# A change to a kernel

A Trainium2 kernel in raw Bass. Each change is traced through the code before it is run; then its result is given, and at the end why.

## The inputs

From the reference program:

~~~python
kernel_name = 'mk_vit_tower_d1_tok_img768_r4_1faef9'
~~~

The reference program's inputs, by name, type and shape:

~~~text
x: float32 [64, 12, 224, 224]
L0_tok_channel_weights: float32 [12, 192]
L0_attn_Wq: float32 [192, 192]
L0_attn_bq: float32 [192]
L0_attn_Wk: float32 [192, 192]
L0_attn_bk: float32 [192]
L0_attn_Wv: float32 [192, 192]
L0_attn_bv: float32 [192]
L0_ffn_w_router: float32 [4, 192]
L0_ffn_gamma1: float32 [192]
L0_ffn_beta1: float32 [192]
L0_ffn_w1: float32 [1344, 192]
L0_ffn_b1: float32 [1344]
L0_ffn_w2: float32 [384, 960]
L0_ffn_b2: float32 [384]
~~~

## The kernel

This version passes the check below. Parts that the changes do not touch are left out, as marked.

~~~python
from contextlib import ExitStack
import numpy as np
import concourse.bass as bass
from concourse import mybir
ALU = mybir.AluOpType
ACT = mybir.ActivationFunctionType
AX = mybir.AxisListType
F32 = mybir.dt.float32
F16 = mybir.dt.float16
C, SIDE, PATCH = 12, 224, 16
GRID = SIDE // PATCH
T = GRID * GRID
HT = T // 2
D = 192
DC = D // 2
E = 4
CAP = T // 2
H, DH = 12, 16
HID = 4 * D
F1 = HID + 3 * D
NF = HID // 128
Z = 2 * C + 1
ZS = Z + 1
U = E * ZS
GRP = 8
QUAD = 4
PAIR = 2
TILES = 3
PLANES = PAIR * C // TILES
PP = PLANES * GRID
XROW = PATCH * SIDE
NX = 3
NSTACK = 3
KS = 96
MISC = 4
ONE = 1
W_LOADS = 20
NP = 8
NRES = 4
REPLACED = -1.0
CONST = {}
_at = 0
for _name, _w in (("ident", 128), ("plane", TILES * PAIR * C), ("mask8", 128), ("one13", 128),
                  ("mask4", 4 * 32 + 4 * 5), ("col8", GRP), ("col4", QUAD), ("rep25", 128), ("rep13", 128),
                  ("rep12", 24), ("mask2", 24), ("emask", 2 * E), ("last", U), ("rowsel", GRID), ("half", 16)):
    CONST[_name] = (_at, _w)
    _at += _w
NCONST = _at
def constants():
    c = np.zeros((128, NCONST), np.float32)
    def put(name, a):
        a = np.asarray(a, np.float32)
        at, w = CONST[name]
        c[: a.shape[0], at:at + w] = a.reshape(a.shape[0], w)
    p, q = np.arange(128)[:, None], np.arange(128)[None, :]
    put("ident", p == q)
    plane = np.zeros((PP, TILES, PAIR * C))
    for t in range(TILES):
        for r in range(PP):
            plane[r, t, t * PLANES + r // GRID] = 1
    put("plane", plane)
    put("mask8", p // 16 == q // 16)
    put("one13", (p == q) & (p % 16 == 13))
    j = np.arange(148)[None, :]
    put("mask4", np.where(j < 128, p // 32 == j // 32, p // 32 == (j - 128) // 5))
    put("col8", p // 16 == np.arange(GRP)[None, :])
    put("col4", p // 32 == np.arange(QUAD)[None, :])
    put("rep25", (q % 32 == p)[:Z])
    put("rep13", (q % 16 == p)[:13])
    k = np.arange(24)
    put("rep12", (k[None, :] % 12 == np.arange(12)[:, None]))
    put("mask2", k[None, :] // 12 == k[:, None] // 12)
    d = np.arange(DC)[:, None, None] + DC * np.arange(2)[None, :, None]
    put("emask", d < (D >> (E - 1 - np.arange(E)))[None, None, :])
    put("last", (np.arange(U) % ZS == Z)[None, :])
    put("rowsel", p[:PP] % GRID == np.arange(GRID)[None, :])
    put("half", np.full((128, 16), -0.5))
    return c
PIECES = GRID // 2
ROUNDS = -(-CAP // 8)
AHEAD = 2
FC2 = 6
MIX_LAG = 5
def pooling(dg, m, start, pace, more=True):
    ops = []
    for t in range(TILES):
        for p in range(PIECES):
            slot = start + pace * (PIECES * t + p)
            ops.append((slot, ("pool", dg, m, t, p)))
        ops.append((slot + 1, ("own_row", dg, m, t)))
        if more or TILES * m + t + NX < TILES * GRP // PAIR:
            ops.append((slot + 2, ("fetch", dg, m, t)))
    ops += [(slot + 2.5, ("planes", dg, m)), (slot + 4, ("tok", dg, m))]
    return ops
def routing(dg, at):
    ops = [(at, ("take", dg)), (at + 1, ("norm1_scale", dg)), (at + 3.5, ("norm1", dg)),
           (at + 4.5, ("norm1_turn", dg)), (at + 5.5, ("norm1_key", dg)), (at + 6.5, ("own_image", dg, 0, 0))]
    at += 7.5
    for i in range(GRP):
        if i + 1 < GRP:
            ops.append((at + 1.2 * i, ("own_image", dg, i + 1, 0)))
        ops.append((at + 1.2 * i, ("first_max", dg, i)))
    at += 1.2 * GRP
    ops += [(at, ("shift1", dg)), (at + 1, ("shift1_turn", dg)), (at + 2, ("shift1_key", dg)),
            (at + 3, ("own_image", dg, 0, 1))]
    at += 4
    for i in range(GRP):
        if i + 1 < GRP:
            ops.append((at + i, ("own_image", dg, i + 1, 1)))
        ops.append((at + i, ("first_exp", dg, i)))
        ops.append((at + i + 1.5, ("first_mix", dg, i)))
    for q in range(GRP // QUAD):
        for k, name in enumerate(("stream_sum", "stream", "stream_turn", "stream_norm")):
            ops.append((at + 2 + 4 * q + QUAD - 0.2 + k, (name, dg, q)))
    at += 14
    ops += [(at, ("gate_scale", dg)), (at + 2, ("gate_logits", dg)), (at + 4.5, ("gates", dg)),
            (at + 5.5, ("gate_rows", dg))]
    at += 6.5
    for r in range(ROUNDS):
        ops.append((at + 0.5 * r, ("choose", dg, r)))
    at += 0.5 * ROUNDS
    ops += [(at, ("chosen", dg)), (at + 0.5, ("spread", dg))]
    return ops
def turning(dg, at):
    ops = [(at, ("turn_u", dg, 0)), (at + 0.5, ("turn_u", dg, 1)), (at + 1, ("project", dg, 0))]
    return ops + [(at + 1 + 0.5 * i, ("turn_u", dg, i)) for i in range(2, GRP)]
def in_order(ops):
    return [op for _, op in sorted(ops, key=lambda o: o[0])]
def prologue():
    ops = [("load", 0)]
    front = []
    for m in range(GRP // PAIR):
        front += pooling(0, m, TILES * PIECES * m, 1)
    end = TILES * PIECES * GRP // PAIR + 3
    front += routing(0, end)
    for m in range(AHEAD):
        front += pooling(1, m, end + 10 + TILES * PIECES * m, 1)
    front += turning(0, end + 60)
    return ops + in_order(front) + opening(0, False)
def opening(dg, tail):
    ops = []
    last = GRP - 1
    for i in range(GRP):
        if tail:
            if i == 0:
                ops.append(("mix", dg - 1, last, H // QUAD - 1))
            if i == 1:
                ops += [("norm_turn", dg - 1, last, half) for half in range(2)]
            if i == 2:
                ops.append(("norm_back", dg - 1, last))
            if 2 <= i < 2 + FC2 // 2:
                ops += [("fc2", dg - 1, last, k) for k in range(2 * (i - 2), 2 * (i - 2) + 2)]
        if i == 5:
            ops.append(("gate8", dg))
        if i == 0:
            ops.append(("project", dg, 1))
        ops.append(("hidden", dg, i))
        if i == 1:
            ops.append(("values", dg, 0))
        if 1 <= i < 7:
            ops += [("peak", dg, 0, h) for h in range(2 * (i - 1), 2 * (i - 1) + 2)]
        if i == 4:
            ops.append(("shift", dg, 0, 0))
    ops.append(("shift", dg, 0, 1))
    return ops
RESIDUAL = {(0, 5): 0, (0, 10): 1, (1, 5): 2, (1, 10): 3, (2, 5): 4, (3, 5): 5, (4, 5): 6, (5, 1): 7}
def body(pool_next, with_next):
    ops = []
    front = []
    if with_next:
        pace = 0.8
        for m in range(AHEAD, GRP // PAIR):
            front += pooling(1, m, pace * TILES * PIECES * (m - AHEAD), pace, pool_next)
        front += routing(1, 37)
        front += turning(1, 87)
    if pool_next:
        for m in range(AHEAD):
            front += pooling(2, m, 42 + 1.25 * TILES * PIECES * m, 1.25)
    slots = {s: [] for s in range(H * GRP)}
    for slot, op in sorted(front, key=lambda o: o[0]):
        slots[min(int(np.floor(slot)), H * GRP - 1)].append(op)
    for i in range(GRP):
        fill = [slots[H * i + h] for h in range(H)]
        if i:
            fill[0] = [("shift", 0, i, 1)] + fill[0]
            for half in range(2):
                fill[2 + half] = [("norm_turn", 0, i - 1, half)] + fill[2 + half]
            fill[5] = [("norm_back", 0, i - 1)] + fill[5]
            for k in range(FC2):
                fill[4 + k] = [("fc2", 0, i - 1, k)] + fill[4 + k]
        for h in range(H):
            if (i, h) in RESIDUAL:
                fill[h] = fill[h] + [("residual", 0, RESIDUAL[i, h])]
        if i + 1 < GRP:
            fill[7] = [("shift", 0, i + 1, 0)] + fill[7]
            fill[10] = [("values", 0, i + 1)] + fill[10]
        if i + 2 < GRP:
            fill[1] = [("project", 0, i + 2)] + fill[1]
        for h in range(H):
            if i + 1 < GRP:
                ops.append(("peak", 0, i + 1, h))
            ops.append(("score", 0, i, h))
            ops += fill[h]
            if h in (MIX_LAG, QUAD + MIX_LAG):
                ops.append(("mix", 0, i, h // QUAD - 1))
            if i and h == MIX_LAG - 4:
                ops.append(("mix", 0, i - 1, H // QUAD - 1))
    if with_next:
        return ops + opening(1, True)
    ops.append(("mix", 0, GRP - 1, H // QUAD - 1))
    ops += [("norm_turn", 0, GRP - 1, half) for half in range(2)]
    ops.append(("norm_back", 0, GRP - 1))
    return ops + [("fc2", 0, GRP - 1, k) for k in range(FC2)]
def ring_of(op):
    name, key = op[0], op[1:]
    if name == "first_mix":
        g, i = key
        k = [("uT", (g, i // QUAD))]
        return (k if i % QUAD == 0 else []), []
    if name == "stream_sum":
        return [], [("uT", key)]
    if name == "hidden":
        ks = [("hid", key + (b,)) for b in range(NF // 2)]
        return ks, ks
    if name == "project":
        ks = [("q", key), ("k", key)]
# ... lines 227 to 237 left out
ONE_BANK = {"planes", "tok", "norm1_turn", "norm1_key", "first_max", "shift1_turn", "shift1_key", "first_exp",
            "stream", "stream_turn", "stream_norm", "gate_rows", "chosen", "turn_u", "residual", "values",
            "shift", "norm_turn", "norm_back"}
def plan_ring(ops):
    place, count, closed_at, open_ = {}, [0] * MISC, [-MISC + s for s in range(MISC)], set()
    for n, op in enumerate(ops):
        opens, closes = ring_of(op)
        for key in opens:
# ... lines 246 to 248 left out
            count[slot] += 1
            open_.add(slot)
            if key in closes:
                open_.discard(slot)
# ... lines 253 to 258 left out
LINKS = {"take": 2, "norm1_scale": 2, "norm1": 1, "shift1": 2, "stream": 1, "stream_norm": 2, "gate_logits": 5,
         "gates": 5, "gate_rows": 1, "choose": 2, "spread": 1, "gate8": 5}
def link_count(op):
    if op[0] == "choose" and op[2] == ROUNDS - 1:
        return 4
    return LINKS.get(op[0], 0)
def bass_vit_tower(nc, x, cw, Wq, bq, Wk, bk, Wv, bv, w_router, gamma, beta, w1, b1, w2, b2, consts, out):
    B = x.shape[0]
    NG = B // GRP
# ... lines 268 to 271 left out
    with ctx:
        def sb(name, shape, dt=F32):
            return ctx.enter_context(nc.sbuf_tensor(name, shape, dt))
        def sem(name):
            return ctx.enter_context(nc.semaphore(name))
        cst = sb("cst", [128, NCONST])
        def const(name, rows=128):
            at, w = CONST[name]
            return cst[0:rows, at:at + w]
        ident = const("ident")
        xt = sb("xt", [PP, NX, XROW])
        psums = sb("psums", [PP, 2, TILES, GRID])
        spread_p = sb("spread_p", [PP, TILES, GRID, GRID])
        planesT = sb("planesT", [PAIR * C, T])
        tok_raw = sb("tok_raw", [HT, GRP // PAIR, 96])
        wtok = sb("wtok", [HT, 2, GRP, C])
        tmp = sb("tmp", [HT, 2, GRP, 26])
# ... lines 289 to 311 left out
        UT = sb("UT", [U, GRP, T])
# ... lines 313 to 329 left out
        WR = sb("WR", [128, 148])
        G4 = sb("G4", [128, QUAD, D])
        WI = sb("WI", [2 * C, 48])
        M = sb("M", [U, F1])
        w2T = sb("w2T", [128, NF + 2, D])
        banks = [ctx.enter_context(nc.psum_tensor(f"bank{b}", [128, 512], F32)) for b in range(8)]
# ... lines 336 to 338 left out
        qk_dram = nc.dram_tensor("qk_scratch", (2, 2, 2, 2, DC, T), F16, kind="Internal").ap()
        hflat = hid[:, :, :, :].rearrange("p a b c -> p (a b c)")
        n = 0
        def scratch(rows_, *shape):
            nonlocal n
            w = int(np.prod(shape))
            v = hflat[0:rows_, n:n + w]
            n += w
            if len(shape) == 2:
                v = v.rearrange("p (a b) -> p a b", a=shape[0])
            if len(shape) == 3:
                v = v.rearrange("p (a b c) -> p a b c", a=shape[0], b=shape[1])
            return v
        w1_in = scratch(128, 11, D)
        w2_in = scratch(DC, 4, HID + D)
        w1T = scratch(DC, 2, F1)
        G = scratch(Z, D)
        Gc = scratch(Z, D)
        Vp = scratch(C, D)
        w2_sum = both[0:DC, 0:2 * (HID + D)] \
            .rearrange("p (o f) -> p o f", o=2)
        wa_in = Pb[0:DC, :, :, :].rearrange("p a b c -> p (a b c)")[:, 0:3 * 2 * D].rearrange("p (m o d) -> p m o d", m=3, o=2)
        wa_T = UT[0:DC, :, :].rearrange("p i t -> p (i t)")[:, 0:3 * 2 * D].rearrange("p (m o d) -> p m o d", m=3, o=2)
        early = tmp[0:C, :, :, :].rearrange("p a b c -> p (a b c)")
        cw_in = early[:, 0:D]
        cwc = early[:, D:2 * D]
        mean = sb("mean", [Z, 2])
        cwcT = sb("cwcT", [DC, 2, C])
        QKp = sb("QKp", [DC, 2, 2, 13])
        wr_in = wtok[0:E, :, :, :].rearrange("p a b c -> p (a b c)")
        RT = sb("RT", [DC, 2, E])
        GcT = sb("GcT", [DC, 2, Z])
        gb = sb("gb", [DC, 2, 2])
        GgT = sb("GgT", [DC, 2, ZS])
        L = P1[0:DC, :, :, :].rearrange("p a b c -> p (a b c)")[:, 0:2 * U].rearrange("p (c e z) -> p c e z", c=2, e=E)
        b1_in = M[0:1, :]
        b2_in = oT[0:1, :, :].rearrange("p a b -> p (a b)")[:, 0:3 * D].rearrange("p (a b) -> p a b", a=3)
        A_rep = sb("A_rep", [13, 8, 16])
        S_rep = soft[0:Z, :, :].rearrange("p a b -> p (a b)")[:, 0:148]
        S12 = sb("S12", [C, 24])
        w_in = sem("w_in")
        gp_in = sem("gp_in")
        cst_in = sem("cst_in")
        zeroed = sem("zeroed")
        zeroed_dve = sem("zeroed_dve")
        turn_full, turn_free = sem("turn_full"), sem("turn_free")
        su_dve, su_pe, su_act, su_dma = sem("su_dve"), sem("su_pe"), sem("su_act"), sem("su_dma")
        bias_in = sem("bias_in")
        misc_full = [sem(f"misc_full{s}") for s in range(MISC)]
        misc_free = [sem(f"misc_free{s}") for s in range(MISC)]
        peak_full = [sem(f"peak_full{s}") for s in range(2)]
        peak_free = [sem(f"peak_free{s}") for s in range(2)]
        score_full = [sem(f"score_full{s}") for s in range(2)]
        score_free = [sem(f"score_free{s}") for s in range(2)]
        mixed = sem("mixed")
        x_in = [sem(f"x_in{s}") for s in range(NX)]
        pooled, masked = sem("pooled"), sem("masked")
        planes_out = sem("planes_out")
        tokens_out = sem("tokens_out")
        dve_pow, gp_pow = sem("dve_pow"), sem("gp_pow")
        a_ready, aT_ready, tT_ready = sem("a_ready"), sem("aT_ready"), sem("tT_ready")
        tm_ready = sem("tm_ready")
        max1 = sem("max1")
        x_ready = sem("x_ready")
        P1_ready = sem("P1_ready")
        uT_ready = sem("uT_ready")
        z_ready, zT_ready = sem("z_ready"), sem("zT_ready")
        gates_in, gates_exp = sem("gates_in"), sem("gates_exp")
        prob_ready, sel_rows, sel_ready = sem("prob_ready"), sem("sel_rows"), sem("sel_ready")
        u_ready = sem("u_ready")
        UT_ready = sem("UT_ready")
        hid_ready = sem("hid_ready")
        resid_ready = sem("resid_ready")
        hi_ready, lo_ready = sem("hi_ready"), sem("lo_ready")
        qk_out = sem("qk_out")
        stack_in = [sem(f"stack_in{s}") for s in range(NSTACK)]
        vals_ready = sem("vals_ready")
        peaks_ready = sem("peaks_ready")
        shift_ready = sem("shift_ready")
        shift_in = [sem(f"shift_in{s}") for s in range(2)]
        oT_ready = sem("oT_ready")
        rden_ready, on_ready, onT_ready = sem("rden_ready"), sem("on_ready"), sem("onT_ready")
        gated, fin_ready = sem("gated"), sem("fin_ready")
        out_done = [sem(f"out_done{s}") for s in range(2)]
        link = sem("link")
        waited = sem("waited")
        block = ctx.enter_context(nc.Block())
        class At:
            def __init__(self, section, g):
                self.section, self.g = section, g
                self.place, self.per = rings[section]
                before = {"pro": [], "loop": ["pro"], "pen": ["pro"], "last": ["pro", "pen"]}[section]
                self.turns = {"pro": 0, "loop": g, "pen": NG - 2, "last": NG - 2}[section]
                self.base = [sum(rings[s][1][k] for s in before) for k in range(MISC)]
                self.loop_per = rings["loop"][1]
                self.link_base = sum(links[s] for s in before)
                self.links = 0
            def uses(self, key):
                slot, k = self.place[key]
                return slot, self.turns * self.loop_per[slot] + self.base[slot] + k
            def link_at(self, k):
                return self.turns * links["loop"] + self.link_base + self.links + k
        def run(eng, steps):
            def walk(section, g):
                at = At(section, g)
                for op in sections[section]:
                    if op[0] in steps:
                        steps[op[0]](at, g + op[1], *op[1:])
                    at.links += link_count(op)
            walk("pro", 0)
            with eng.Fori(0, NG - 2) as g:
                walk("loop", g)
            walk("pen", NG - 2)
            walk("last", NG - 1)
        def settled(eng):
            eng.sem_inc(waited, 1)
# ... lines 455 to 462 left out
        for c in range(2):
            for f0 in range(0, 11, 4):
                fs = range(f0, min(f0 + 4, 11))
                end = min(128 * (fs[-1] + 1), F1)
                turns.append(([(w1_in[0:min(128, F1 - 128 * f), f, DC * c:DC * c + DC], 128 * (f - f0),
                                min(128, F1 - 128 * f), DC) for f in fs], w1T[:, c, 128 * f0:end]))
        for f0 in range(0, NF, 2):
            turns.append(([(w2_sum[:, o, 128 * f:128 * f + 128], D * (f - f0) + DC * o, DC, 128)
# ... lines 471 to 477 left out
        NT = len(turns)
        @block.sync
        def _(sp):
# ... lines 481 to 520 left out
            def shift(at, G_, dg, i, part):
                n_ = G_ * GRP + i
                sp.wait_ge(shift_ready, 2 * n_ + part + 1)
                sp.dma_start(qs[KS:KS + 1, i % NSTACK, 6 * part:6 * part + 6, :],
                             shiftT[:, part, :]).then_inc(shift_in[part], 16)
            def fc2(at, G_, dg, i, k):
                if k == FC2 - 1:
                    n_ = G_ * GRP + i
                    sp.wait_ge(fin_ready, n_ + 1 + ONE)
                    sp.dma_start(out[bass.ds(n_, 1)].rearrange("a (h p) d -> p (a h) d", p=HT),
                                 fin[:, i % 2, :, :]).then_inc(out_done[i % 2], 16)
            run(sp, {"project": project, "shift": shift, "fc2": fc2})
            for s in range(2):
                sp.wait_ge(out_done[s], 16 * B // 2 + ONE)
        @block.tensor
        def _(pe):
# ... lines 537 to 597 left out
            def ring(at, *key):
                slot, k = at.uses(key)
                pe.wait_ge(misc_free[slot], k)
                return misc_ps[slot], misc_full[slot]
            def planes(at, G_, dg, m):
                ps, full = ring(at, "planes", (dg, m))
                pe.wait_ge(masked, 4 * G_ + m + 1)
                for t in range(TILES):
                    mm = pe.matmul(ps[0:PAIR * C, 0:T],
                                   const("plane", PP)[:, PAIR * C * t:PAIR * C * t + PAIR * C],
                                   spread_p[:, t, :, :].rearrange("p a b -> p (a b)"),
                                   start=(t == 0), stop=(t == TILES - 1))
                mm.then_inc(full, 1)
            def tok(at, G_, dg, m):
                ps, full = ring(at, "tok", (dg, m))
                pe.wait_ge(planes_out, 4 * G_ + m + 1)
                for h in range(2):
                    mm = pe.matmul(ps[0:HT, 48 * h:48 * h + 48], planesT[:, HT * h:HT * h + HT], WI[:, :],
                                   start=True, stop=True)
                mm.then_inc(full, 1)
            def turn_x(at, key, ready, n_):
                ps, full = ring(at, *key)
                pe.wait_ge(ready, n_)
                for h in range(2):
                    mm = pe.transpose(ps[:, HT * h:HT * h + HT], x_tok[:, h, :, :], ident[0:HT, 0:HT])
                mm.then_inc(full, 1)
            def norm1_turn(at, G_, dg):
                turn_x(at, ("norm1_turn", (dg,)), a_ready, G_ + 1)
            def norm1_key(at, G_, dg):
                ps, full = ring(at, "norm1_key", (dg,))
                pe.wait_ge(aT_ready, 2 * G_ + 1)
                pe.matmul(ps[:, 0:T], Abd[:, 0, :], aT[:, :], start=True, stop=True).then_inc(full, 1)
            def first_max(at, G_, dg, i):
                ps, full = ring(at, "first_max", (dg, i))
                pe.wait_ge(tm_ready, 2 * GRP * G_ + i + 1)
                for h in range(2):
                    mm = pe.matmul(ps[0:HT, T * h:T * h + T], tm[:, i % 2, HT * h:HT * h + HT], aT[:, :],
                                   start=True, stop=True)
                mm.then_inc(full, 1)
            def shift1_turn(at, G_, dg):
                turn_x(at, ("shift1_turn", (dg,)), x_ready, G_ + 1)
            def shift1_key(at, G_, dg):
                ps, full = ring(at, "shift1_key", (dg,))
                pe.wait_ge(aT_ready, 2 * G_ + 2)
                pe.matmul(ps[:, 0:T], Abd[:, 1, :], xT[:, :], start=True, stop=True).then_inc(full, 1)
            def first_exp(at, G_, dg, i):
                ps, full = ring(at, "first_exp", (dg, i))
                pe.wait_ge(tm_ready, 2 * GRP * G_ + GRP + i + 1)
                for h in range(2):
                    mm = pe.matmul(ps[0:HT, T * h:T * h + T], aT[:, HT * h:HT * h + HT], tm[:, i % 2, :],
                                   start=True, stop=True)
                mm.then_inc(full, 1)
# ... lines 650 to 660 left out
            def stream(at, G_, dg, q):
                ps, full = ring(at, "stream", (dg, q))
                pe.wait_ge(uT_ready, 2 * G_ + q + 1)
                for h in range(2):
                    mm = pe.transpose(ps[0:HT, 128 * h:128 * h + 128], uT[:, HT * h:HT * h + HT], ident)
                mm.then_inc(full, 1)
            def stream_turn(at, G_, dg, q):
                ps, full = ring(at, "stream_turn", (dg, q))
                pe.wait_ge(z_ready, 2 * G_ + q + 1)
                for h in range(2):
                    mm = pe.transpose(ps[:, HT * h:HT * h + HT], z_tok[:, h, QUAD * q:QUAD * q + QUAD, :],
                                      ident[0:HT, 0:HT])
                mm.then_inc(full, 1)
            def stream_norm(at, G_, dg, q):
                ps, full = ring(at, "stream_norm", (dg, q))
                pe.wait_ge(zT_ready, 2 * G_ + q + 1)
                for h in range(2):
                    mm = pe.matmul(ps[0:HT, 148 * h:148 * h + 148], zT[:, q, HT * h:HT * h + HT], WR[:, :],
                                   start=True, stop=True)
                mm.then_inc(full, 1)
            def gate_rows(at, G_, dg):
                ps, full = ring(at, "gate_rows", (dg,))
                pe.wait_ge(prob_ready, G_ + 1)
                for h in range(2):
                    mm = pe.transpose(ps[0:GRP * E, HT * h:HT * h + HT], prob[:, h, :], ident[0:HT, 0:HT])
                mm.then_inc(full, 1)
            def chosen(at, G_, dg):
                ps, full = ring(at, "chosen", (dg,))
                pe.wait_ge(sel_rows, G_ + 1)
                settled(pe)
                for h in range(2):
                    mm = pe.transpose(ps[0:HT, 32 * h:32 * h + 32], rows[:, HT * h:HT * h + HT],
                                      ident[0:32, 0:32])
                mm.then_inc(full, 1)
            def turn_u(at, G_, dg, i):
                ps, full = ring(at, "turn_u", (dg, i))
                pe.wait_ge(u_ready, G_ + 1)
                for h in range(2):
                    mm = pe.transpose(ps[0:U, HT * h:HT * h + HT],
                                      u_tok[:, GRP * h + i, :, :], ident[0:HT, 0:HT])
                mm.then_inc(full, 1)
            def residual(at, G_, dg, i):
                ps, full = ring(at, "residual", (dg, i))
                for h in range(2):
                    mm = pe.matmul(ps[0:HT, D * h:D * h + D], zT[:, i // QUAD, HT * h:HT * h + HT],
                                   G4[:, i % QUAD, :], start=True, stop=True)
                mm.then_inc(full, 1)
# ... lines 708 to 725 left out
            def values(at, G_, dg, i):
                ps, full = ring(at, "values", (dg, i))
                for h in range(2):
                    mm = pe.matmul(ps[0:HT, D * h:D * h + D], UT[:, i, HT * h:HT * h + HT],
                                   M[:, HID + 2 * D:F1], start=True, stop=True)
                mm.then_inc(full, 1)
# ... lines 732 to 741 left out
            def shift(at, G_, dg, i, part):
                ps, full = ring(at, "shift", (dg, i, part))
                pe.wait_ge(peaks_ready, 2 * (GRP * G_ + i) + part + 1)
                for q in range(2):
                    mm = pe.transpose(ps[0:6, HT * q:HT * q + HT], peaks[:, part, q, :], ident[0:HT, 0:HT])
                mm.then_inc(full, 1)
# ... lines 748 to 770 left out
            def norm_turn(at, G_, dg, i, half):
                ps, full = ring(at, "norm_turn", (dg, i, half))
                pe.wait_ge(oT_ready, 3 * (GRP * G_ + i + 1))
                for c in range(3):
                    mm = pe.transpose(ps[0:HT, 128 * c:128 * c + 128], oT[:, c, HT * half:HT * half + HT], ident)
                mm.then_inc(full, 1)
# ... lines 777 to 784 left out
            def fc2(at, G_, dg, i, k):
# ... lines 786 to 796 left out
                if k == FC2 - 1:
                    mm.then_inc(misc_full[slot], 1)
            run(pe, {"planes": planes, "tok": tok, "norm1_turn": norm1_turn, "norm1_key": norm1_key,
                     "first_max": first_max, "shift1_turn": shift1_turn, "shift1_key": shift1_key,
                     "first_exp": first_exp, "first_mix": first_mix, "stream": stream,
# ... lines 802 to 806 left out
        def _(act):
# ... lines 808 to 823 left out
            def ring(at, *key):
                slot, k = at.uses(key)
                act.wait_ge(misc_full[slot], k + 1)
                return misc_ps[slot], misc_free[slot]
            def load_tile(G_, t):
                first_plane = (G_ * (GRP // PAIR) + t // TILES) * PAIR * C + (t % TILES) * PLANES
                act.dma_start(xt[:, t % NX, :],
                              x.rearrange("b c (i k) w -> (b c i) (k w)", k=PATCH)
                              [bass.ds(first_plane * GRID, PP), :]).then_inc(x_in[t % NX], 16)
            def load(at, G_, dg):
                for t in range(NX):
                    load_tile(G_, t)
            def fetch(at, G_, dg, m, t):
                n_ = TILES * m + t
                act.wait_ge(pooled, 12 * G_ + n_ + 1)
                over, n_ = divmod(n_ + NX, TILES * GRP // PAIR)
                load_tile(G_ + over, n_)
            def planes(at, G_, dg, m):
                ps, free = ring(at, "planes", (dg, m))
                evac(planesT[:, :], ps[0:PAIR * C, 0:T], free, planes_out, 4 * G_ + m + 1)
            def evac(dst, src, free, ready, n_):
                act.copy(dst, src).then_inc(ready, 1)
                act.wait_ge(ready, n_)
                act.sem_inc(free, 1)
            def norm1_turn(at, G_, dg):
                ps, free = ring(at, "norm1_turn", (dg,))
                evac(aT[:, :], ps[:, 0:T], free, aT_ready, 2 * G_ + 1)
            def norm1_key(at, G_, dg):
                ps, free = ring(at, "norm1_key", (dg,))
                evac(tT[:, :], ps[:, 0:T], free, tT_ready, 2 * G_ + 1)
            def shift1_turn(at, G_, dg):
                ps, free = ring(at, "shift1_turn", (dg,))
                evac(xT[:, :], ps[:, 0:T], free, aT_ready, 2 * G_ + 2)
            def shift1_key(at, G_, dg):
                ps, free = ring(at, "shift1_key", (dg,))
                act.wait_ge(tm_ready, 2 * GRP * G_ + GRP)
                evac(tT[:, :], ps[:, 0:T], free, tT_ready, 2 * G_ + 2)
            def first_exp(at, G_, dg, i):
                ps, free = ring(at, "first_exp", (dg, i))
                act.activation(P1[:, i % 2, :, :].rearrange("p a b -> p (a b)"), ps[0:HT, 0:2 * T], ACT.Exp,
                               scale=float(D) ** -0.5).then_inc(P1_ready, 1)
                act.wait_ge(P1_ready, GRP * G_ + i + 1)
                act.sem_inc(free, 1)
            def stream_sum(at, G_, dg, q):
                ps, free = ring(at, "uT", (dg, q))
                evac(uT[:, :], ps[:, 0:T], free, uT_ready, 2 * G_ + q + 1)
            def stream_turn(at, G_, dg, q):
                ps, free = ring(at, "stream_turn", (dg, q))
                evac(zT[:, q, :], ps[:, 0:T], free, zT_ready, 2 * G_ + q + 1)
            def gate_exp(at, G_, dg):
                act.wait_ge(gates_in, G_ + 1)
                act.activation(soft[:, 1, :], soft[:, 0, :], ACT.Exp).then_inc(gates_exp, 1)
# ... lines 876 to 884 left out
            def values(at, G_, dg, i):
                ps, free = ring(at, "values", (dg, i))
                evac(vals[:, i % 2, :, :, 0:DH], ps[0:HT, 0:2 * D].rearrange("p (a h d) -> p a h d", a=2, d=DH),
                     free, vals_ready, GRP * G_ + i + 1)
            def turn_u(at, G_, dg, i):
                ps, free = ring(at, "turn_u", (dg, i))
                evac(UT[:, i, :], ps[0:U, 0:T], free, UT_ready, GRP * G_ + i + 1)
            def hidden(at, G_, dg, i):
                for b in range(NF // 2):
                    ps, free = ring(at, "hid", (dg, i, b))
                    act.activation(hid[:, i, 2 * b:2 * b + 2, :].rearrange("p a b -> p (a b)"),
                                   ps[:, 0:2 * T], ACT.Gelu).then_inc(free, 1)
# ... lines 897 to 904 left out
            def shift(at, G_, dg, i, part):
                n_ = GRP * G_ + i
                ps, free = ring(at, "shift", (dg, i, part))
                act.wait_ge(shift_in[part], 16 * n_ + ONE)
                evac(shiftT[:, part, :], ps[0:6, 0:T], free, shift_ready, 2 * n_ + part + 1)
            def score(at, G_, dg, i, h):
                s = h % 2
                n_ = GRP * G_ + i
                act.wait_ge(score_full[s], 6 * n_ + h // 2 + 1)
                act.activation(Pb[:, (H * i + h) % NP, :, :].rearrange("p a b -> p (a b)"), score_ps[s][0:HT, 0:2 * T],
                               ACT.Exp, scale=float(DH) ** -0.5).then_inc(score_free[s], 1)
            def mix(at, G_, dg, i, c):
                n_ = 3 * (GRP * G_ + i) + c
                slot, k = at.uses(("O", (dg, i, c)))
                act.wait_ge(mixed, QUAD * (n_ + 1))
                act.sem_inc(misc_full[slot], 1)
                act.wait_ge(on_ready, 2 * (GRP * G_ + i) + ONE)
                evac(oT[:, c, :], misc_ps[slot][:, 0:T], misc_free[slot], oT_ready, n_ + 1)
            def norm_back(at, G_, dg, i):
                n_ = GRP * G_ + i
                ps, free = ring(at, "norm_back", (dg, i))
                act.wait_ge(gated, n_ + ONE)
                evac(onT[0:DC, :, :].rearrange("p a b -> p (a b)"), ps[0:DC, 0:2 * T], free, onT_ready, n_ + 1)
            run(act, {"load": load, "fetch": fetch, "planes": planes, "norm1_turn": norm1_turn,
                      "norm1_key": norm1_key, "shift1_turn": shift1_turn, "shift1_key": shift1_key,
                      "first_exp": first_exp, "stream_sum": stream_sum, "stream_turn": stream_turn,
# ... lines 931 to 934 left out
        def _(dve):
# ... lines 936 to 949 left out
            def done(ins):
                nonlocal k
                k += 1
                ins.then_inc(zeroed_dve, 1)
                dve.wait_ge(zeroed_dve, k)
            done(dve.tensor_reduce(mean[0:C, 0:1], cw_in[:, :], AX.X, ALU.add))
            done(dve.tensor_scalar(mean[0:C, 1:2], mean[0:C, 0:1], 1.0 / D, None, ALU.mult))
            dve.tensor_scalar(cwc[:, :], cw_in[:, :], mean[0:C, 1:2], None, ALU.subtract).then_inc(su_dve, 1)
            dve.tensor_tensor(w2_sum, w2_in[:, 0:2, :], w2_in[:, 2:4, :], ALU.add).then_inc(su_dve, 1)
            dve.tensor_tensor(b2_in[:, 2, :], b2_in[:, 0, :], b2_in[:, 1, :], ALU.add).then_inc(su_dve, 1)
            dve.memset(peaks[:, :, :, :], 0.0).then_inc(su_dve, 1)
            dve.wait_ge(su_dma, 16)
            done(dve.tensor_reduce(mean[:, 0:1], G, AX.X, ALU.add))
            done(dve.tensor_scalar(mean[:, 1:2], mean[:, 0:1], 1.0 / D, None, ALU.mult))
            dve.tensor_scalar(Gc, G, mean[:, 1:2], None, ALU.subtract).then_inc(su_dve, 1)
            dve.wait_ge(su_pe, 5)
            dve.tensor_copy(A_rep[:, :, 0:13], banks[2][0:13, 0:13].unsqueeze(1).broadcast_to([13, 8, 13]))
            dve.tensor_scalar(S_rep[:, 0:128].rearrange("p (a b) -> p a b", a=4)[:, :, 0:Z],
                              banks[3][0:Z, 0:Z].unsqueeze(1).broadcast_to([Z, 4, Z]), 1.0 / D, None, ALU.mult)
            dve.tensor_scalar(S12[:, :].rearrange("p (a b) -> p a b", a=2),
                              banks[3][0:C, 0:C].unsqueeze(1).broadcast_to([C, 2, C]), 1.0 / D, None, ALU.mult)
            dve.tensor_copy(S_rep[:, 128:148].rearrange("p (a b) -> p a b", a=4)[:, :, 0:E],
                            banks[0][0:Z, 64:64 + E].unsqueeze(1).broadcast_to([Z, 4, E]))
            dve.tensor_copy(S_rep[:, 128:148].rearrange("p (a b) -> p a b", a=4)[:, :, E:E + 1],
                            mean[:, 1:2].unsqueeze(1).broadcast_to([Z, 4, 1])).then_inc(su_dve, 1)
            dve.wait_ge(turn_free, NT)
            for c in range(2):
                dve.tensor_scalar(GgT[:, c, 0:Z], GcT[:, c, :], gb[:, 0, c:c + 1], None, ALU.mult)
                done(dve.tensor_copy(GgT[:, c, Z:ZS], gb[:, 1, c:c + 1]))
                last = dve.tensor_tensor(L[:, c, :, :], GgT[:, c, :].unsqueeze(1).broadcast_to([DC, E, ZS]),
                                         const("emask", DC)[:, E * c:E * c + E].unsqueeze(2)
                                         .broadcast_to([DC, E, ZS]), ALU.mult)
            last.then_inc(su_dve, 1)
            dve.wait_ge(su_pe, 9)
            done(dve.tensor_tensor(Abd[:, 0, :], banks[1][:, 0:128], const("mask8"), ALU.mult))
            dve.tensor_tensor(Abd[:, 1, :], Abd[:, 0, :], const("one13"), ALU.add)
            dve.tensor_tensor(WR[:, :], banks[2][:, 128:276], const("mask4"), ALU.mult)
            for j in range(QUAD):
                dve.tensor_scalar(G4[:, j, :], banks[3][:, 128:128 + D], const("col4")[:, j:j + 1], None,
                                  ALU.mult)
            dve.tensor_tensor(WI[:, 0:24], banks[0][0:24, 128:152], const("mask2", 24), ALU.mult)
            dve.tensor_copy(WI[:, 24:48], ident[0:24, 0:24]).then_inc(su_dve, 1)
            def ring(at, *key):
                slot, k_ = at.uses(key)
                dve.wait_ge(misc_full[slot], k_ + 1)
                return misc_ps[slot], misc_free[slot]
            state = [0]
            def chain(at, ins):
                state[0] += 1
                ins.then_inc(link, 1)
                dve.wait_ge(link, at.link_at(state[0]))
            def linked(op, count):
                assert state[0] == count, (op, state[0])
                state[0] = 0
            def pool(at, G_, dg, m, t, p):
                n_ = TILES * m + t
                if p == 0:
                    dve.wait_ge(x_in[n_ % NX], 16 * (TILES * (GRP // PAIR) // NX * G_ + n_ // NX + 1))
                    dve.wait_ge(masked, 4 * G_ + max(m - 1, 0))
                v = xt[:, n_ % NX, :].rearrange("p (k j w) -> p j k w", k=PATCH, w=PATCH)
                last = dve.tensor_reduce(psums[:, m % 2, t, 2 * p:2 * p + 2], v[:, 2 * p:2 * p + 2, :, :],
                                         AX.XY, ALU.add)
                if p == PIECES - 1:
                    last.then_inc(pooled, 1)
            def tok(at, G_, dg, m):
                ps, free = ring(at, "tok", (dg, m))
                dve.tensor_copy(tok_raw[:, m, :], ps[0:HT, 0:96]).then_inc(free, 1)
            def take(at, G_, dg):
                slot, k_ = at.uses(("tok", (dg, GRP // PAIR - 1)))
                dve.wait_ge(misc_free[slot], k_ + 1)
                v = tok_raw[:, :, :].rearrange("p m (h w x) -> p m h w x", h=2, w=2)
                chain(at, dve.tensor_copy(wtok[:, :, :, :].rearrange("p h (m b) c -> p m h (b c)", b=PAIR),
                                          v[:, :, :, 0, :]))
                for h in range(2):
                    last = dve.tensor_copy(z_tok[:, h, :, 0:C].rearrange("p (m b) c -> p m b c", b=PAIR),
                                           v[:, :, h, 1, :].rearrange("p m (b c) -> p m b c", b=PAIR))
                chain(at, last)
                linked("take", 2)
            def norm1_scale(at, G_, dg):
                t12 = tmp[:, :, :, 0:C].rearrange("p h i c -> p (h i) c")
                chain(at, dve.tensor_tensor(t12, z_tok[:, :, :, 0:C].rearrange("p h i c -> p (h i) c"),
                                            wtok[:, :, :, :].rearrange("p h i c -> p (h i) c"), ALU.mult))
                chain(at, dve.tensor_reduce(var[:, 0, :], t12, AX.X, ALU.add))
                dve.tensor_scalar(var[:, 1, :], var[:, 0, :], 1e-5, None, ALU.add).then_inc(dve_pow, 1)
                linked("norm1_scale", 2)
            def norm1(at, G_, dg):
                dve.wait_ge(gp_pow, 3 * G_ + 1)
                chain(at, dve.tensor_tensor(
                    a_tok[:, :, :, 0:C].rearrange("p h i c -> p (h i) c"),
                    z_tok[:, :, :, 0:C].rearrange("p h i c -> p (h i) c"),
                    var[:, 2, :].unsqueeze(2).broadcast_to([HT, 2 * GRP, C]), ALU.mult))
                dve.tensor_copy(x_tok[:, :, :, :], a_tok[:, :, :, 0:16]).then_inc(a_ready, 1)
                linked("norm1", 1)
            def first_max(at, G_, dg, i):
                ps, free = ring(at, "first_max", (dg, i))
                dve.tensor_reduce(nm1[:, :, i], ps[0:HT, 0:2 * T].rearrange("p (h k) -> p h k", h=2),
                                  AX.X, ALU.max, negate=True).then_inc(free, 1)
            def shift1(at, G_, dg):
                slot, k_ = at.uses(("first_max", (dg, GRP - 1)))
                dve.wait_ge(misc_free[slot], k_ + 1)
                dve.wait_ge(a_ready, G_ + 1)
                chain(at, dve.tensor_copy(x_tok[:, :, :, 13], nm1[:, :, :]))
                chain(at, dve.tensor_copy(x_tok[:, :, :, 12], a_tok[:, :, :, 12]))
                dve.sem_inc(x_ready, 1)
                linked("shift1", 2)
            def stream(at, G_, dg, q):
                i = QUAD * q
                ps, free = ring(at, "stream", (dg, q))
                v = ps[0:HT, 0:256].rearrange("p (h i c) -> p h i c", h=2, i=QUAD)
                chain(at, dve.reciprocal(urec[:, :, :], v[:, :, :, 12]))
                for h in range(2):
                    last = dve.tensor_tensor(z_tok[:, h, i:i + QUAD, C:Z], v[:, h, :, 0:13],
                                             urec[:, h, :].unsqueeze(2).broadcast_to([HT, QUAD, 13]), ALU.mult)
                last.then_inc(z_ready, 1)
                dve.wait_ge(z_ready, 2 * G_ + q + 1)
                dve.sem_inc(free, 1)
                linked("stream", 1)
            def stream_norm(at, G_, dg, q):
# ... lines 1068 to 1075 left out
                chain(at, dve.tensor_reduce(var[:, 3, :].rearrange("p (h i) -> p h i", h=2)[:, :, i:i + QUAD],
                                            tmp[:, :, i:i + QUAD, 0:Z], AX.X, ALU.add))
                for h in range(2):
                    last = dve.tensor_copy(lg[:, h, i:i + QUAD, :],
# ... lines 1080 to 1085 left out
            def wide(a):
                return a.unsqueeze(2).broadcast_to([HT, 2 * GRP, E])
            s0, s1, s2 = (soft[:, k_, :].rearrange("p (n e) -> p n e", e=E) for k_ in range(3))
            def gate_scale(at, G_, dg):
                dve.tensor_scalar(var[:, 1, :], var[:, 3, :], 1e-5, None, ALU.add).then_inc(dve_pow, 1)
            def gate_logits(at, G_, dg):
                lgv = lg[:, :, :, :].rearrange("p h i e -> p (h i) e")
# ... lines 1093 to 1099 left out
                chain(at, dve.tensor_tensor(var[:, 5, :], var[:, 4, :], var[:, 3, :], ALU.mult))
                dve.tensor_scalar(var[:, 1, :], var[:, 5, :], 1e-6, None, ALU.add).then_inc(dve_pow, 1)
                linked("gate_logits", 5)
            def gates(at, G_, dg):
                dve.wait_ge(gp_pow, 3 * G_ + 3)
                chain(at, dve.tensor_tensor(var[:, 7, :], var[:, 6, :], var[:, 2, :], ALU.mult))
                chain(at, dve.tensor_scalar(var[:, 5, :], var[:, 6, :], 1.0, None, ALU.add))
                dve.wait_ge(gates_exp, G_ + 1)
                chain(at, dve.tensor_reduce(red[:, 1, :], s1, AX.X, ALU.add))
                chain(at, dve.reciprocal(red[:, 2, :], red[:, 1, :]))
                pr = prob[:, :, :].rearrange("p h (i e) -> p (h i) e", e=E)
                chain(at, dve.tensor_tensor(pr, s1, wide(red[:, 2, :]), ALU.mult))
                dve.sem_inc(prob_ready, 1)
                linked("gates", 5)
            def gate_rows(at, G_, dg):
                ps, free = ring(at, "gate_rows", (dg,))
                chain(at, dve.tensor_copy(rows[:, :], ps[0:GRP * E, 0:T]))
                dve.sem_inc(free, 1)
                linked("gate_rows", 1)
# ... lines 1119 to 1129 left out
            def chosen(at, G_, dg):
                ps, free = ring(at, "chosen", (dg,))
                dve.tensor_copy(sel[:, :, :].rearrange("p h w -> p (h w)"), ps[0:HT, 0:64]).then_inc(sel_ready, 1)
                dve.wait_ge(sel_ready, G_ + 1)
                dve.sem_inc(free, 1)
# ... lines 1135 to 1145 left out
            def gates8(at, G_, dg):
# ... lines 1147 to 1152 left out
                chain(at, dve.tensor_tensor(gate8[:, :, 2:4], cg[:, :, 2:3].broadcast_to([HT, n_, 2]),
                                            gate8[:, :, 4:6], ALU.add))
                chain(at, dve.tensor_tensor(gate8[:, :, 1:2], cg[:, :, 1:2], gate8[:, :, 2:3], ALU.add))
                chain(at, dve.tensor_tensor(gate8[:, :, 0:1], cg[:, :, 0:1], gate8[:, :, 1:2], ALU.add))
                linked("gate8", 5)
            def project(at, G_, dg, i):
# ... lines 1159 to 1168 left out
            def peak(at, G_, dg, i, h):
                s = h % 2
                n_ = 6 * (GRP * G_ + i) + h // 2 + 1
                dve.wait_ge(peak_full[s], n_)
                dve.tensor_reduce(peaks[:, h // 6, :, h % 6],
                                  peak_ps[s][0:HT, 0:2 * T].rearrange("p (q k) -> p q k", q=2),
                                  AX.X, ALU.max, negate=True).then_inc(peak_free[s], 1)
                if h % 6 == 5:
                    dve.wait_ge(peak_free[s], n_ + ONE)
                    dve.sem_inc(peaks_ready, 1)
            def norm_turn(at, G_, dg, i, half):
                n_ = 2 * (GRP * G_ + i) + half
                ps, free = ring(at, "norm_turn", (dg, i, half))
                v = ps[0:HT, 0:384].rearrange("p (h w) -> p h w", w=32)
                dve.reciprocal(rden[:, half, :], v[:, :, DH]).then_inc(rden_ready, 1)
                dve.wait_ge(rden_ready, n_ + 1)
                dve.tensor_tensor(on_tok[:, half, :].rearrange("p (h d) -> p h d", d=DH), v[:, :, 0:DH],
                                  rden[:, half, :].unsqueeze(2).broadcast_to([HT, H, DH]), ALU.mult) \
                    .then_inc(on_ready, 1)
                dve.wait_ge(on_ready, n_ + 1 + ONE)
                dve.sem_inc(free, 1)
            def fc2(at, G_, dg, i, k_):
                if k_ == FC2 - 1:
                    n_ = GRP * G_ + i
                    ps, free = ring(at, "B", (dg, i))
                    dve.wait_ge(out_done[i % 2], 16 * (GRP // 2 * G_ + i // 2) + ONE)
                    for h in range(2):
                        last = dve.tensor_tensor(
                            fin[:, i % 2, h, :].rearrange("p (s w) -> p s w", s=8),
                            ps[0:HT, D * h:D * h + D].rearrange("p (s w) -> p s w", s=8),
                            gate8[:, GRP * h + i, :].unsqueeze(2).broadcast_to([HT, 8, D // 8]), ALU.mult)
                    last.then_inc(gated, 1)
                    dve.wait_ge(gated, n_ + 1 + ONE)
                    dve.sem_inc(free, 1)
            run(dve, {"pool": pool, "tok": tok, "take": take, "norm1_scale": norm1_scale, "norm1": norm1,
                      "first_max": first_max, "shift1": shift1, "stream": stream, "stream_norm": stream_norm,
                      "gate_scale": gate_scale, "gate_logits": gate_logits, "gates": gates,
                      "gate_rows": gate_rows, "choose": choose, "chosen": chosen, "spread": spread,
                      "gate8": gates8, "project": project, "peak": peak, "norm_turn": norm_turn, "fc2": fc2})
        @block.gpsimd
        def _(pool_e):
            gp = pool_e
            gp.memset(ks[:, :, :, :], 0.0).then_inc(gp_in, 1)
            gp.wait_ge(gp_in, 1)
            gp.memset(ks[KS:KS + 1, :, :, :], 1.0).then_inc(zeroed, 1)
            gp.wait_ge(zeroed, 1)
            gp.wait_ge(cst_in, 16)
            def own_row(at, G_, dg, m, t):
                if t == 0:
                    gp.wait_ge(planes_out, 4 * G_ + m)
                gp.wait_ge(pooled, 12 * G_ + TILES * m + t + 1)
                last = gp.tensor_tensor(
                    spread_p[:, t, :, :],
                    psums[:, m % 2, t, :].unsqueeze(1).broadcast_to([PP, GRID, GRID]),
                    const("rowsel", PP).unsqueeze(2).broadcast_to([PP, GRID, GRID]), ALU.mult)
                if t == TILES - 1:
                    last.then_inc(masked, 1)
            def rsqrt(G_, n_):
                gp.wait_ge(dve_pow, 3 * G_ + n_)
                gp.tensor_tensor(var[:, 2, :], var[:, 1, :], const("half", HT), ALU.pow).then_inc(gp_pow, 1)
            def norm1_scale(at, G_, dg):
                rsqrt(G_, 1)
            def gate_scale(at, G_, dg):
                rsqrt(G_, 2)
            def gate_logits(at, G_, dg):
                rsqrt(G_, 3)
            def own_image(at, G_, dg, i, second):
                if i == 0:
                    gp.wait_ge(tT_ready, 2 * G_ + second + 1)
                if i >= 2:
                    slot, k_ = at.uses((("first_max", "first_exp")[second], (dg, i - 2)))
                    gp.wait_ge(misc_full[slot], k_ + 1)
                settled(gp)
                gp.tensor_scalar(tm[:, i % 2, :], tT[:, :], const("col8")[:, i:i + 1], 1.0, ALU.mult, ALU.mult) \
                    .then_inc(tm_ready, 1)
            def fc2(at, G_, dg, i, k_):
                if k_ == FC2 - 1:
                    n_ = GRP * G_ + i
                    gp.wait_ge(gated, n_ + 1 + ONE)
                    gp.wait_ge(resid_ready, n_ + 1)
                    gp.tensor_tensor(fin[:, i % 2, :, :], fin[:, i % 2, :, :], resid[:, i % NRES, :, :], ALU.add) \
                        .then_inc(fin_ready, 1)
            run(gp, {"own_row": own_row, "norm1_scale": norm1_scale, "gate_scale": gate_scale,
                     "gate_logits": gate_logits, "own_image": own_image, "fc2": fc2})
_INS = ["x", "L0_tok_channel_weights", "L0_attn_Wq", "L0_attn_bq", "L0_attn_Wk", "L0_attn_bk", "L0_attn_Wv",
        "L0_attn_bv", "L0_ffn_w_router", "L0_ffn_gamma1", "L0_ffn_beta1", "L0_ffn_w1", "L0_ffn_b1",
        "L0_ffn_w2", "L0_ffn_b2"]
def kernel(**inputs):
    import concourse.bacc as _bacc
    from concourse.bass_utils import run_bass_kernel_spmd as _run
    nc = _bacc.Bacc("TRN2", target_bir_lowering=False, num_devices=1)
    arrays, args = {}, []
    for name in _INS:
        a = np.ascontiguousarray(inputs[name])
        arrays[f"in_{name}_dram"] = a
        args.append(nc.dram_tensor(f"in_{name}_dram", a.shape, mybir.dt.from_np(a.dtype), kind="ExternalInput").ap())
    arrays["in_consts_dram"] = constants()
    args.append(nc.dram_tensor("in_consts_dram", (128, NCONST), F32, kind="ExternalInput").ap())
    shape = (inputs["x"].shape[0], T, D)
    args.append(nc.dram_tensor("out_0_dram", shape, F32, kind="ExternalOutput").ap())
    bass_vit_tower(nc, *args)
    r = _run(nc, [arrays], core_ids=[0])
    return r.results[0]["out_0_dram"]
~~~

## The check

Each version is built for the chip and then run in the instruction-level simulator with its race detector on. The run must end, and the outputs must be finite and agree with the reference within bounds. A version can fail by a data race, a semaphore race, a deadlock, NaN or inf, wrong values, a read of memory that it has not written, or a refusal by the build. The simulator fills memory that was never written with NaN and refuses most reads of bytes that still belong to an earlier tile.

## Change 1, to the kernel above

~~~diff
--- before.py
+++ after.py
@@ -77,6 +77,8 @@
     put("half", np.full((128, 16), -0.5))
     return c
 PIECES = GRID // 2
+HALVES = 4
+SPLIT = 2
 ROUNDS = -(-CAP // 8)
 AHEAD = 2
 FC2 = 6
@@ -86,7 +88,11 @@
     for t in range(TILES):
         for p in range(PIECES):
             slot = start + pace * (PIECES * t + p)
-            ops.append((slot, ("pool", dg, m, t, p)))
+            if p < HALVES:
+                ops.append((slot, ("halve", dg, m, t, p)))
+            if p >= PIECES - SPLIT:
+                ops.append((slot + 2, ("pool", dg, m, t, p - PIECES + SPLIT)))
+        slot += 2
         ops.append((slot + 1, ("own_row", dg, m, t)))
         if more or TILES * m + t + NX < TILES * GRP // PAIR:
             ops.append((slot + 2, ("fetch", dg, m, t)))
@@ -392,7 +398,7 @@
         score_free = [sem(f"score_free{s}") for s in range(2)]
         mixed = sem("mixed")
         x_in = [sem(f"x_in{s}") for s in range(NX)]
-        pooled, masked = sem("pooled"), sem("masked")
+        pooled, masked, halved = sem("pooled"), sem("masked"), sem("halved")
         planes_out = sem("planes_out")
         tokens_out = sem("tokens_out")
         dve_pow, gp_pow = sem("dve_pow"), sem("gp_pow")
@@ -1004,12 +1010,13 @@
             def pool(at, G_, dg, m, t, p):
                 n_ = TILES * m + t
                 if p == 0:
-                    dve.wait_ge(x_in[n_ % NX], 16 * (TILES * (GRP // PAIR) // NX * G_ + n_ // NX + 1))
+                    dve.wait_ge(halved, 12 * G_ + n_ + 1)
                     dve.wait_ge(masked, 4 * G_ + max(m - 1, 0))
-                v = xt[:, n_ % NX, :].rearrange("p (k j w) -> p j k w", k=PATCH, w=PATCH)
-                last = dve.tensor_reduce(psums[:, m % 2, t, 2 * p:2 * p + 2], v[:, 2 * p:2 * p + 2, :, :],
+                w = GRID // SPLIT
+                v = xt[:, n_ % NX, 0:XROW // 2].rearrange("p (k j w) -> p j k w", k=PATCH // 2, w=PATCH)
+                last = dve.tensor_reduce(psums[:, m % 2, t, w * p:w * p + w], v[:, w * p:w * p + w, :, :],
                                          AX.XY, ALU.add)
-                if p == PIECES - 1:
+                if p == SPLIT - 1:
                     last.then_inc(pooled, 1)
             def tok(at, G_, dg, m):
                 ps, free = ring(at, "tok", (dg, m))
@@ -1223,6 +1230,15 @@
                     const("rowsel", PP).unsqueeze(2).broadcast_to([PP, GRID, GRID]), ALU.mult)
                 if t == TILES - 1:
                     last.then_inc(masked, 1)
+            def halve(at, G_, dg, m, t, p):
+                n_ = TILES * m + t
+                if p == 0:
+                    gp.wait_ge(x_in[n_ % NX], 16 * (TILES * (GRP // PAIR) // NX * G_ + n_ // NX + 1))
+                w = XROW // 2 // HALVES
+                top = xt[:, n_ % NX, w * p:w * p + w]
+                last = gp.tensor_tensor(top, top, xt[:, n_ % NX, XROW // 2 + w * p:XROW // 2 + w * p + w], ALU.add)
+                if p == HALVES - 1:
+                    last.then_inc(halved, 1)
             def rsqrt(G_, n_):
                 gp.wait_ge(dve_pow, 3 * G_ + n_)
                 gp.tensor_tensor(var[:, 2, :], var[:, 1, :], const("half", HT), ALU.pow).then_inc(gp_pow, 1)
@@ -1248,7 +1264,7 @@
                     gp.wait_ge(resid_ready, n_ + 1)
                     gp.tensor_tensor(fin[:, i % 2, :, :], fin[:, i % 2, :, :], resid[:, i % NRES, :, :], ALU.add) \
                         .then_inc(fin_ready, 1)
-            run(gp, {"own_row": own_row, "norm1_scale": norm1_scale, "gate_scale": gate_scale,
+            run(gp, {"halve": halve, "own_row": own_row, "norm1_scale": norm1_scale, "gate_scale": gate_scale,
                      "gate_logits": gate_logits, "own_image": own_image, "fc2": fc2})
 _INS = ["x", "L0_tok_channel_weights", "L0_attn_Wq", "L0_attn_bq", "L0_attn_Wk", "L0_attn_bk", "L0_attn_Wv",
         "L0_attn_bv", "L0_ffn_w_router", "L0_ffn_gamma1", "L0_ffn_beta1", "L0_ffn_w1", "L0_ffn_b1",
~~~

### Trace

1. The hunks in order.
 - Constants: `HALVES = 4` and `SPLIT = 2` are added.
 - `pooling`: seven `pool` ops per tile become four `halve` ops (p = 0..3) at their slots, plus two `pool` ops (from p = 5 and 6) at slot+2. Then `slot += 2` runs, which moves `own_row`, `fetch`, `planes` and `tok`.
 - Semaphores: `halved` is added.
 - DVE `pool`: it waits on `halved` instead of `x_in`, reads the first half of `xt`, and writes 7 columns of `psums` per op.
 - GpSimd `halve`: it waits on `x_in`, adds the lower half of `xt` onto the top half in place, and increments `halved`.
 - The `run(gp, ...)` table gains `halve`. `prologue`, `routing` and `body` are not touched.

2. Arithmetic of `halve`. XROW = 16·224 = 3584, so half is 1792 and w = 1792/4 = 448. The pieces are 0:448, 448:896, 896:1344 and 1344:1792, paired with 1792:2240 up to 3136:3584. An offset of 1792 is exactly 8 pixel rows, so row k gains row k+8 at the same column. The pieces cover every column once.

3. Arithmetic of `pool`. The view `"p (k j w) -> p j k w", k=PATCH // 2, w=PATCH` over 1792 elements gives k=8, j=14, w=16. The local `w = GRID // SPLIT` = 7 is separate from the rearrange keyword. p=0 writes columns 0:7 and p=1 writes 7:14, so all 14 sums exist before `last.then_inc(pooled, 1)`. The sums match the reference, apart from rounding order.

4. Operand legality. `halve` has two fp32 SBUF inputs and an SBUF output, on 112 partitions from partition 0, on GpSimd. No PSUM is touched. The output equals the first input exactly. Each Q7 core serves the same 16 partitions in each op, so the warning in the Trainium skill's GPSIMD Engine Reference about reading another core's partitions does not apply: the four ops touch disjoint columns anyway, and each lane stays in its partition.

5. Can the DMA overwrite `xt` while GpSimd still reads it? `fetch` waits `pooled` >= 12G+n+1, and that increment follows DVE's `wait_ge(halved, 12G+n+1)`, which follows `halve` piece 3. Pieces 0..2 precede it on the GpSimd queue, which the skill's TensorE page describes as strict FIFO per Q7. The reload of slot n%3 is therefore ordered behind both readers. The first loads need `x_in` 16, and tile 3 needs 32: 16·(3//3+1) = 32. The wait formula is the old one, moved to GpSimd.

6. `psums` reuse. `pool` for m=2 waits `masked` >= 4G+1, meaning `own_row(0,2)` is finished, and buffer 0 is then free. For m=0 of the next group it waits 4(G+1), meaning all four are done. This wait is unchanged.

7. GpSimd order within one m. `own_row(m,t)` sits at start+7t+6+2+1 = start+7t+9, and `halve(m,t+1,·)` sits at start+7t+7..10. So three halves of the next tile come before `own_row(m,t)`. They need `x_in` for that tile. For tile 3 it comes from `fetch(0,0)` at slot 6+2+2 = 10, which needs only `pooled` >= 1. DVE reaches that after `halved` >= 1. No cycle exists here.

8. Does the two-slot move of `planes` and `tok` keep them ahead of their consumers? In `prologue`, m=3 has start 63. The last piece is t=2, p=6, at 63+14+6 = 83. In the old version `planes` was at 85.5 and `tok` at 83+4 = 87. Now slot = 85, so `planes` is at 87.5 and `tok` at 89.

9. Consumer placement: `end = TILES * PIECES * GRP // PAIR + 3` = 84+3 = 87, and `routing(0, end)` starts with `(at, ("take", dg))` at 87. Formerly `tok(0,3)` and `take` tied at 87, and Python's stable sort kept `tok` first because `pooling` is appended before `routing`. Now the order is `take` 87, `planes` 87.5, `norm1_scale` 88, `tok` 89.

10. What does `take` wait for? `slot, k_ = at.uses(("tok", (dg, GRP // PAIR - 1)))`, then `dve.wait_ge(misc_free[slot], k_ + 1)`. The increment for that use is DVE's own `dve.tensor_copy(tok_raw[:, m, :], ps[0:HT, 0:96]).then_inc(free, 1)` in `tok`, for m=3. `run` walks the section list in order, so DVE's stream holds `take`'s wait before `tok(0,3)`.

11. Could another increment reach k_+1? The printed readers free a slot once per use. PE starts use k only after `pe.wait_ge(misc_free[slot], k)`, so the use after this one cannot be filled, nor freed, before the free of `tok(0,3)`. Part of `plan_ring` is left out, but its printed role is to number uses per slot, and both `take` and `tok` look up the same entry. Nothing printed supplies a spare increment.

12. Following the stall: DVE sits at `take`. `pool(0,3,2,·)` at 84 and 85 already ran, so GpSimd reaches `own_row(0,3,2)` at 86, ACT copies `planes`, and PE fills `tok(0,3)` with `misc_full` raised. DVE never issues the copy. ACT and GpSimd then stop on DVE's later products (`a_ready`, `dve_pow`). The run cannot end.

13. The same check in `body`: m=3 starts at 0.8·21 = 16.8, its last piece is at 32.8, and `tok` moves from 36.8 to 38.8, while `routing(1, 37)` puts `take` at 37. The loop would block the same way, but the prologue blocks first.

14. Weighing. The halving arithmetic, the `xt` reuse chain and the `halved` counts hold. The fault is the order on DVE: `take` at 87 waits for an increment that only the later `tok` at 89 on the same in-order queue makes. This happens on every schedule, and nothing found earlier in the run is a race. The forecast is a deadlock in the first group's prologue.

Verdict before the run: it deadlocks (chance of passing: 3 in 100).

### Result

The version deadlocked.

~~~text
DeadlockException: Deadlock detected!
simulate(): machine quiescent with 23 timeline(s) still parked — deadlock:
  core 0 I-11935: parked on SemWait { wait: SyncWait { sync_type: semaphore, id: 137, ant_name: Some("dve_pow"), wait_mode: sem_ge_imm, wait_value: Some(1), wait_reg: None }, receive_overhead_ns: 35 }
  core 0 I-6248: parked on SemWait { wait: SyncWait { sync_type: semaphore, id: 112, ant_name: Some("misc_full0"), wait_mode: sem_ge_imm, wait_value: Some(3), wait_reg: None }, receive_overhead_ns: 8 }
  core 0 I-776: parked on SemWait { wait: SyncWait { sync_type: semaphore, id: 139, ant_name: Some("a_ready"), wait_mode: sem_ge_imm, wait_value: Some(1), wait_reg: None }, receive_overhead_ns: 29 }
  core 0 I-91: parked on SemWait { wait: SyncWait { sync_type: semaphore, id: 158, ant_name: Some("hi_ready"), wait_mode: sem_ge_imm, wait_value: Some(2), wait_reg: None }, receive_overhead_ns: 0 }
  core 0 I-9299: parked on SemWait { wait: SyncWait { sync_type: semaphore, id: 119, ant_name: Some("misc_free3"), wait_mode: sem_ge_imm, wait_value: Some(2), wait_reg: None }, receive_overhead_ns: 7 }
[cut]
~~~

## Trying a fix

Steps 9 to 12 found it: `take` precedes `tok(0,3)` on DVE, so `norm1_scale` never raises `dve_pow` to 1 nor `norm1` `a_ready`, as reported. Step 13 is the loop's copy. Removing `slot += 2` cures both, provided `own_row` still follows `pool`; delaying `routing(1, ...)` would disturb `turning`.

~~~diff
--- before.py
+++ after.py
@@ -93,6 +93,5 @@
             if p >= PIECES - SPLIT:
                 ops.append((slot + 2, ("pool", dg, m, t, p - PIECES + SPLIT)))
-        slot += 2
-        ops.append((slot + 1, ("own_row", dg, m, t)))
+        ops.append((slot + 2, ("own_row", dg, m, t)))
         if more or TILES * m + t + NX < TILES * GRP // PAIR:
             ops.append((slot + 2, ("fetch", dg, m, t)))
~~~

`planes` and `tok` return to 85.5 and 87 in the prologue and `tok` to 36.8 in the body, so `take` follows the copy it waits for. At slot+2 the stable sort keeps `pool`, `own_row`, `fetch` in that order, so each wait's producer stays earlier in the list. The risk is a second fault hidden by the early stall, such as a race on `xt` or a changed expert choice from rounding; the printed waits cover `xt`. Chance of passing: 86 in 100.

The patched version passed the check.

The run confirms that the new order ends with right outputs; the patched version was not run on a chip. It cures the fault and keeps the halving, but gives up the two-slot delay of `fetch`, `planes` and `tok`, and one slot of `own_row`'s. Whether `own_row` has to follow `pool` in the list, as the proviso asks, was not tested: the two run on different engines, and `own_row` waits on `pooled` in any case. Delaying `routing` and `turning` together in both lists would be another place, not tried here.

## Why change 1 failed

The rule comes from the code: `run` emits each engine's ops in list order, so a wait placed before the same engine's only matching increment never ends.

Before the change the prologue was protected only by the append order at a tie, and the loop by 36.8 against 37.

A chip would hang too: the wait stands in the same engine's stream ahead of its only increment.

The trace in hindsight. The forecast was right, by the right cause; steps 8 to 11 decided it.

Step 7 is false in "three halves of the next tile come before `own_row(m,t)`". The halves sit at start+7t+7, +8, +9, +10 and `own_row` at +9. The tie goes to `own_row`, appended first, so at the pace of 1 that the step uses two precede it.

Step 12 is false in "ACT and GpSimd then stop on DVE's later products (`a_ready`, `dve_pow`)". PE waits on `a_ready` in `turn_x`; ACT's `norm1_turn` waits on `misc_full`.

Step 11 leaned on the partly left-out `plan_ring`; the result settles that no spare increment came. Step 13's second fault, in the loop, was never reached by a run. The patched version lacks it.

To carry over. When a change shifts slots in a sorted op list, recompute the slot of every producer and consumer that share an in-order engine, ties included, in both the prologue and the loop. A wait that only the engine's own increment can meet must come out after the op that makes it; across engines, look for a cycle of waits.
